# A change to a kernel

A Trainium2 kernel in Tile for eight cores. Each change is traced through the code before it is run; then its result is given, and at the end why.

## The inputs

From the reference program:

~~~python
kernel_name = 'mk_decoder_postln_d1_seqx_r8_94738b'
~~~

The reference program's inputs, by name, type and shape, before any split over the cores:

~~~text
x: bfloat16 [8, 256, 128]
ctx_1024: bfloat16 [8, 512, 128]
L0_attn_Wq: bfloat16 [128, 128]
L0_attn_bq: bfloat16 [128]
L0_attn_Wk: bfloat16 [128, 128]
L0_attn_bk: bfloat16 [128]
L0_attn_Wv: bfloat16 [128, 128]
L0_attn_bv: bfloat16 [128]
L0_attn_Wo: bfloat16 [128, 128]
L0_attn_bo: bfloat16 [128]
L0_xattn_Wq: bfloat16 [128, 128]
L0_xattn_bq: bfloat16 [128]
L0_xattn_Wk: bfloat16 [128, 128]
L0_xattn_bk: bfloat16 [128]
L0_xattn_Wv: bfloat16 [128, 128]
L0_xattn_bv: bfloat16 [128]
L0_xattn_Wo: bfloat16 [128, 128]
L0_xattn_bo: bfloat16 [128]
L0_ffn_router_w: bfloat16 [8, 128]
L0_ffn_gate_w: bfloat16 [8, 352, 128]
L0_ffn_up_w: bfloat16 [8, 352, 128]
L0_ffn_down_w: bfloat16 [8, 128, 352]
~~~

## The kernel

This version passes the check below.

~~~python
import numpy as np
import concourse.bass as bass
import concourse.tile as tile
from concourse import mybir
from concourse.libnrt import PhysicalAddress, get_dma_mask_from_physical, logical_to_physical_core_id
F32 = mybir.dt.float32
BF16 = mybir.dt.bfloat16
F16 = mybir.dt.float16
I32 = mybir.dt.int32
ACT = mybir.ActivationFunctionType
ALU = mybir.AluOpType
AX = mybir.AxisListType
ET = mybir.EngineType
GROUPS = [list(range(8))]
N_TOK = 256
N_CTX = 512
D = 128
H = 16
E = 8
NE = 8
FF = 352
SCALE = float(1.0 / np.sqrt(8.0))
SHIFT1 = -14.0
SHIFT2 = -5.0
EPS = 1e-5
MAGIC = 1594953841.7
RA = -2.2533051957380437
RB = 2.282518791203062
def input_shard_spec():
    ax = ("core_a", "core_b", "hbm")
    return {
        "x": (ax, None, None),
        "ctx_1024": (ax, None, None),
        "L0_ffn_gate_w": (ax, None, None),
        "L0_ffn_up_w": (ax, None, None),
        "L0_ffn_down_w": (ax, None, None),
    }
def kernel(tc, ins, outs):
    nc = tc.nc
    out = outs[0]
    with (
        tc.sbuf_pool(name="cst", bufs=1) as cst,
        tc.sbuf_pool(name="wrk", bufs=2) as wrk,
        tc.psum_pool(name="pmm", bufs=1) as pmm,
        tc.psum_pool(name="pav", bufs=1) as pav,
        tc.psum_pool(name="psc", bufs=3) as psc,
        tc.manual_schedule(engines={ET.PE, ET.Activation, ET.DVE}),
    ):
        def mm_tile(shape, dtype=F32, name="mm"):
            return pmm.tile(shape, dtype, tag="mm", name=name)
        def sc_tile(shape, dtype=F32, name="sc"):
            return psc.tile(shape, dtype, tag="sc", name=name)
        V, S, T, G = nc.vector, nc.scalar, nc.tensor, nc.gpsimd
        a = "L0_attn_"
        b = "L0_xattn_"
        def row(key):
            return ins[key][:].rearrange("(o d) -> o d", o=1)
        def col(key):
            return ins[key][:].rearrange("(p o) -> p o", o=1)
        def c(shape, dtype, name):
            return cst.tile(shape, dtype, name=name)
        x_sb = c([128, 2, D], BF16, "x_sb")
        nc.sync.dma_start(out=x_sb[:], in_=ins["x"][0].rearrange("(p t) d -> p t d", t=2))
        W = {}
        def load_w(eng, key, name):
            W[name] = c([D, D], BF16, name)
            eng.dma_start(out=W[name][:], in_=ins[key][:, :])
        load_w(nc.scalar, a + "Wk", "wk")
        bq_c = c([128, 1], BF16, "bq_c")
        nc.sync.dma_start(out=bq_c[:], in_=col(a + "bq"))
        load_w(nc.scalar, a + "Wq", "wq")
        rw_sb = c([NE, D], BF16, "rw_sb")
        nc.scalar.dma_start(out=rw_sb[:], in_=ins["L0_ffn_router_w"][:, :])
        load_w(nc.sync, a + "Wv", "wv")
        load_w(nc.sync, a + "Wo", "wo")
        ctx_sb = c([128, 4, D], BF16, "ctx_sb")
        nc.sync.dma_start(out=ctx_sb[:], in_=ins["ctx_1024"][0].rearrange("(p t) d -> p t d", t=4))
        load_w(nc.sync, b + "Wk", "wkx")
        load_w(nc.sync, b + "Wq", "wqx")
        load_w(nc.sync, b + "Wv", "wvx")
        S.preload_act_table_set("natural_log_exp_and_others")
        ones = c([128, 128], BF16, "ones")
        V.memset(ones[:], 1.0)
        idb = c([128, 128], BF16, "idb")
        G.memset(idb[:], 1.0)
        G.affine_select(out=idb[:], in_=idb[:], compare_op=ALU.is_equal, fill=0.0, base=0,
                        pattern=[[-1, 128]], channel_multiplier=1)
        ip = c([128, 1], I32, "ip")
        G.iota(ip[:], pattern=[[0, 1]], base=0, channel_multiplier=1)
        idf = c([128, 128], F32, "idf")
        bv_c = c([128, 1], BF16, "bv_c")
        G.dma_start(out=bv_c[:], in_=col(a + "bv"))
        bo_r = c([128, D], BF16, "bo_r")
        V.memset(bo_r[:], 0.0)
        G.dma_start(out=bo_r[0:1, :], in_=row(a + "bo"))
        bqx_r = c([1, D], BF16, "bqx_r")
        G.dma_start(out=bqx_r[:], in_=row(b + "bq"))
        bvx_r = c([128, D], BF16, "bvx_r")
        V.memset(bvx_r[:], 0.0)
        G.dma_start(out=bvx_r[0:1, :], in_=row(b + "bv"))
        rank8 = c([128, NE], F32, "rank8")
        G.iota(rank8[:], pattern=[[-1, NE]], base=NE, channel_multiplier=0, allow_small_or_imprecise_dtypes=True)
        wox = c([128, D], BF16, "wox")
        nc.sync.dma_start(out=wox[:], in_=ins[b + "Wo"][:, :])
        gu_n = c([128, 2, 3, D], BF16, "gu_n")
        dn_n = c([128, 384], BF16, "dn_n")
        V.memset(gu_n[:, :, 2, :], 0.0)
        V.memset(dn_n[:, 352:384], 0.0)
        for k, key in enumerate(("L0_ffn_gate_w", "L0_ffn_up_w")):
            nc.sync.dma_start(
                out=gu_n[:, k, 0:2, :], in_=ins[key][0, 0:256, :].rearrange("(c p) d -> p c d", p=128))
            nc.sync.dma_start(out=gu_n[0:96, k, 2, :], in_=ins[key][0, 256:352, :])
        nc.sync.dma_start(out=dn_n[:, 0:352], in_=ins["L0_ffn_down_w"][0])
        box_c = c([128, 1], BF16, "box_c")
        nc.sync.dma_start(out=box_c[:], in_=col(b + "bo"))
        eps_t = c([128, 1], F32, "eps_t")
        V.memset(eps_t[:], EPS)
        warm = mm_tile([128, 4, 128], name="warm")
        def warm_up(n):
            for i in range(n):
                T.matmul(warm[:, i % 4, :], lhsT=ones[:], rhs=ones[:], start=True, stop=True)
        warm_up(18)
        one0 = c([128, 128], BF16, "one0")
        V.memset(one0[:], 0.0)
        V.memset(one0[0:1, :], 1.0)
        v2 = c([128, 2, D + 1], F32, "v2")
        V.memset(v2[:, :, D:], 1.0)
        v_aug = c([128, 4, H, 32], F16, "v_aug")
        bq_pad = c([128, 4, 4, 4, E], BF16, "bq_pad")
        V.memset(bq_pad[:], 0.0)
        wq_rep = c([128, 4, 4, 4, E], BF16, "wq_rep")
        wk_rep = c([128, 4, 4, 4, E], BF16, "wk_rep")
        def gje(t):
            return t[:].rearrange("p (j g e) -> p g j e", g=4, j=4)
        for src, dst in ((W["wkx"], wk_rep), (W["wqx"], wq_rep)):
            for r in range(4):
                G.tensor_copy(out=dst[:, :, :, r, :], in_=gje(src))
        for r in range(4):
            G.tensor_copy(out=bq_pad[0:1, :, :, r, :], in_=gje(bqx_r))
        G.memset(v_aug[:].rearrange("p t h e -> p (t h e)").bitcast(F32),
                 float(np.array([0x3C003C00], dtype=np.uint32).view(np.float32)[0]))
        p = sc_tile([128, 256], BF16)
        for t in range(2):
            T.transpose(p[:, t * 128:(t + 1) * 128], x_sb[:, t, :], idb[:])
        warm_up(3)
        xT = c([128, 256], BF16, "xT")
        V.tensor_copy(out=xT[:], in_=p[:])
        bq_f = c([128, 1], F32, "bq_f")
        V.tensor_copy(out=bq_f[:], in_=bq_c[:])
        pk = sc_tile([128, 256], name="pk")
        T.matmul(pk[:], lhsT=W["wk"][:], rhs=xT[:], start=True, stop=True)
        pq = sc_tile([128, 256], name="pq")
        T.matmul(pq[:], lhsT=W["wq"][:], rhs=xT[:], start=True, stop=True)
        pv = sc_tile([128, 256], name="pv")
        T.matmul(pv[:], lhsT=W["wv"][:], rhs=xT[:], start=True, stop=True)
        warm_up(3)
        kT = c([128, 256], F32, "kT")
        S.activation(kT[:], pk[:], ACT.Copy)
        qT = c([128, 256], F32, "qT")
        V.tensor_scalar(out=qT[:, 0:128], in0=pq[:, 0:128], scalar1=bq_f[:], scalar2=SCALE, op0=ALU.add, op1=ALU.mult)
        bv_f = c([128, 1], F32, "bv_f")
        V.tensor_copy(out=bv_f[:], in_=bv_c[:])
        V.tensor_scalar(out=qT[:, 128:], in0=pq[:, 128:], scalar1=bq_f[:], scalar2=SCALE, op0=ALU.add, op1=ALU.mult)
        wo_f = c([128, 128], F32, "wo_f")
        V.tensor_copy(out=wo_f[:], in_=W["wo"][:])
        vT = c([128, 256], F32, "vT")
        S.activation(vT[:], pv[:], ACT.Identity, bias=bv_f[:])
        P1 = c([128, 2, 2, 128], F32, "P1")
        def self_scores(t):
            ss = sc_tile([128, 256], name="ss")
            for k in range(2):
                T.matmul(ss[:, k * 128:(k + 1) * 128], lhsT=kT[:, k * 128:(k + 1) * 128],
                         rhs=qT[:, t * 128:(t + 1) * 128], start=True, stop=True)
            return ss
        def self_exp(t, ss):
            S.activation(P1[:, t].rearrange("p a b -> p (a b)"), ss[:], ACT.Exp, bias=SHIFT1)
        ss0 = self_scores(0)
        self_exp(0, ss0)
        rb = c([D, D + NE], BF16, "rb")
        rwl = c([D, NE], BF16, "rwl")
        ra_f = c([128, D + NE], F32, "ra_f")
        box_bc = c([128, 128], BF16, "box_bc")
        woT = c([128, 128], BF16, "woT")
        rsum = c([NE, 1], F32, "rsum")
        rmean = c([NE, 1], F32, "rmean")
        rwc = c([NE, D], F32, "rwc")
        G.tensor_copy(out=rb[:, 0:D], in_=idb[:])
        G.tensor_copy(out=ra_f[:, 0:D], in_=wox[:])
        G.tensor_copy(out=box_bc[:], in_=box_c[:].to_broadcast([128, 128]))
        V.tensor_copy(out=idf[:], in_=idb[:])
        V.tensor_reduce(out=rsum[:], in_=rw_sb[:], axis=AX.X, op=ALU.add)
        V.tensor_scalar(out=rmean[:], in0=rsum[:], scalar1=1.0 / D, scalar2=None, op0=ALU.mult)
        V.tensor_scalar(out=rwc[:], in0=rw_sb[:], scalar1=rmean[:], scalar2=None, op0=ALU.subtract)
        pvp = [sc_tile([128, 128], name="pvp0"), sc_tile([128, 128], name="pvp1")]
        for t in range(2):
            T.matmul(pvp[t][:], lhsT=one0[:], rhs=bo_r[:], start=True, stop=False)
            T.matmul(pvp[t][:], lhsT=vT[:, t * 128:(t + 1) * 128], rhs=wo_f[:], start=False, stop=True)
        V.tensor_copy(out=v2[:, 0, 0:D], in_=pvp[0][:])
        S.activation(v2[:, 1, 0:D], pvp[1][:], ACT.Copy)
        pc = sc_tile([128, 512], BF16, name="pc")
        for t in range(4):
            T.transpose(pc[:, t * 128:(t + 1) * 128], ctx_sb[:, t, :], idb[:])
        cT = c([128, 512], BF16, "cT")
        S.activation(cT[:], pc[:], ACT.Copy)
        def self_out(t, po):
            for k in range(2):
                T.matmul(po[:], lhsT=P1[:, t, k, :], rhs=v2[:, k, :], start=(k == 0), stop=(k == 1))
        def ln_stats(z, name):
            st = wrk.tile([128, 6], F32, tag=name + "st", name=name + "st")
            V.bn_stats(out=st[:], in_=z)
            mv = wrk.tile([128, 2], F32, tag=name + "mv", name=name + "mv")
            V.bn_aggr(out=mv[:], in_=st[:])
            return mv
        def rstd_act(mv, name, eps):
            lnv = wrk.tile([128, 1], F32, tag=name + "ln", name=name + "ln")
            S.activation(lnv[:], mv[:, 1:2], ACT.Ln, bias=eps)
            rs = wrk.tile([128, 1], F32, tag=name + "rs", name=name + "rs")
            S.activation(rs[:], lnv[:], ACT.Exp, scale=-0.5)
            return rs
        def rstd_steps(v, name):
            y = wrk.tile([128, 1], F32, tag=name + "y", name=name + "y")
            V.tensor_scalar(out=y[:].bitcast(I32), in0=v[:].bitcast(I32), scalar1=-0.5, scalar2=MAGIC,
                            op0=ALU.mult, op1=ALU.add)
            yield y
            tt = wrk.tile([128, 1], F32, tag=name + "t", name=name + "t")
            V.scalar_tensor_tensor(out=tt[:], in0=y[:], scalar=v[:], in1=y[:], op0=ALU.mult, op1=ALU.mult)
            yield y
            u = wrk.tile([128, 1], F32, tag=name + "u", name=name + "u")
            V.scalar_tensor_tensor(out=u[:], in0=tt[:], scalar=RA, in1=tt[:], op0=ALU.add, op1=ALU.mult)
            yield y
            r = wrk.tile([128, 1], F32, tag=name + "r", name=name + "r")
            V.scalar_tensor_tensor(out=r[:], in0=u[:], scalar=RB, in1=y[:], op0=ALU.add, op1=ALU.mult)
            yield r
        def rstd_seed(mv, name):
            v = wrk.tile([128, 1], F32, tag=name + "v", name=name + "v")
            V.tensor_scalar(out=v[:], in0=mv[:, 1:2], scalar1=EPS, scalar2=None, op0=ALU.add)
            return v
        l1z, l1m, l1e, l1r = {}, {}, {}, {}
        def run(gen, n=99):
            for _ in range(n):
                if next(gen, "end") == "end":
                    break
        recs = c([128, 34], F32, "recs")
        lims = c([128, 2, 34], F32, "lims")
        G.memset(lims[:, 0, 0:32], 1.0 / 32768.0)
        G.memset(lims[:, 1, 0:32], 20.0)
        G.memset(lims[:, 0, 32:34], 1e-30)
        G.memset(lims[:, 1, 32:34], 1e20)
        def self_ln(t, po):
            z = wrk.tile([128, 128], F32, tag="z1", name="z1")
            V.scalar_tensor_tensor(out=z[:], in0=x_sb[:, t, :], scalar=po[:, D:D + 1], in1=po[:, 0:D],
                                   op0=ALU.mult, op1=ALU.add)
            l1z[t] = z
            yield
            s6 = wrk.tile([128, 6], F32, tag="l1st", name="l1st")
            V.bn_stats(out=s6[:], in_=z[:])
            epsd = recs[:, 32 + t:33 + t]
            V.tensor_scalar(out=epsd, in0=po[:, D:D + 1], scalar1=po[:, D:D + 1], scalar2=EPS,
                            op0=ALU.mult, op1=ALU.mult)
            l1e[t] = epsd
            yield
            mv = wrk.tile([128, 2], F32, tag="l1mv", name="l1mv")
            V.bn_aggr(out=mv[:], in_=s6[:])
            l1m[t] = mv
            yield
        def self_rstd(t):
            v = wrk.tile([128, 1], F32, tag="l1v", name="l1v")
            V.tensor_scalar(out=v[:], in0=l1m[t][:, 1:2], scalar1=l1e[t], scalar2=None, op0=ALU.add)
            yield
            for y in rstd_steps(v, "l1"):
                yield
            l1r[t] = y
        def x1_of(z, mv, rs):
            x1 = wrk.tile([128, 128], F32, tag="x1", name="x1")
            V.tensor_scalar(out=x1[:], in0=z[:], scalar1=mv[:, 0:1], scalar2=rs[:], op0=ALU.subtract, op1=ALU.mult)
            return x1
        x1T = [None, None]
        q_sb = [c([128, 4, 128], BF16, "q%d" % t) for t in range(2)]
        def x1_transposed(t, x1, alloc):
            p = alloc([128, 128])
            T.transpose(p[:], x1[:], idf[:])
            x1_split(t, p)
        def x1_split(t, p):
            xh = c([128, 128], BF16, "x1h%d" % t)
            xl = c([128, 128], BF16, "x1l%d" % t)
            V.tensor_copy(out=xh[:], in_=p[:])
            V.tensor_tensor(out=xl[:], in0=p[:], in1=xh[:], op=ALU.subtract)
            x1T[t] = (xh, xl)
        def q_proj(t, tile_, gs=range(4), first=0, parts=(0, 1, 2)):
            lhs = (bq_pad, wq_rep, wq_rep)
            rhs = (ones,) + x1T[t]
            for i in parts:
                for g in gs:
                    T.matmul(tile_[:, g, :], lhsT=lhs[i][:, g].rearrange("p j r e -> p (j r e)"), rhs=rhs[i][:],
                             start=(i == 0 and g == first), stop=(i == 2), skip_group_check=True)
        def q_split(t, tile_, gs, between=None, eng=None):
            qh = wrk.tile([128, 4, 128], BF16, tag="qh", name="qh")
            if eng is V:
                V.tensor_copy(out=qh[:, gs, :], in_=tile_[:, gs, :])
            else:
                S.activation(qh[:, gs, :], tile_[:, gs, :], ACT.Copy)
            if between is not None:
                run(between, 1)
            V.scalar_tensor_tensor(out=q_sb[t][:, gs, :], in0=qh[:, gs, :], scalar=nmask[:], in1=tile_[:, gs, :],
                                   op0=ALU.mult, op1=ALU.add)
        k_sb = [c([128, N_CTX], BF16, "k%d" % g) for g in range(4)]
        def k_mm(g, pk=None):
            if pk is None:
                pk = sc_tile([128, 512], name="pkx")
            T.matmul(pk[:], lhsT=wk_rep[:, g].rearrange("p j r e -> p (j r e)"), rhs=cT[:], start=True, stop=True)
            return pk
        def k_low(g, kh, pk, cs=slice(0, 512)):
            V.scalar_tensor_tensor(out=k_sb[g][:, cs], in0=kh[:, cs], scalar=nmaskk[:], in1=pk[:, cs],
                                   op0=ALU.mult, op1=ALU.add)
        pr = mm_tile([128, 128], name="pr")
        T.transpose(pr[:, 0:NE], rwc[:], idf[0:NE, 0:NE])
        po0 = pav.tile([128, D + 1], F32, tag="av", name="po0")
        self_out(0, po0)
        nmask = c([128, 1], F32, "nmask")
        nmaskk = c([128, 1], F32, "nmaskk")
        ipb = c([128, 1], I32, "ipb")
        ipk = c([128, 1], I32, "ipk")
        V.tensor_scalar(out=ipb[:], in0=ip[:], scalar1=16, scalar2=None, op0=ALU.bitwise_and)
        V.tensor_scalar(out=ipk[:], in0=ip[:], scalar1=8, scalar2=None, op0=ALU.bitwise_and)
        V.tensor_scalar(out=nmask[:], in0=ipb[:], scalar1=-1.0 / 16, scalar2=None, op0=ALU.mult)
        V.tensor_scalar(out=nmaskk[:], in0=ipk[:], scalar1=-1.0 / 8, scalar2=None, op0=ALU.mult)
        V.tensor_copy(out=rb[:, D:], in_=pr[:, 0:NE])
        pk0 = k_mm(0)
        ss1 = self_scores(1)
        V.tensor_tensor(out=rwl[:], in0=pr[:, 0:NE], in1=rb[:, D:], op=ALU.subtract)
        prw = mm_tile([128, 128], BF16, name="prw")
        T.transpose(prw[:], wox[:], idb[:])
        run(self_ln(0, po0))
        nlow = c([128, 128], BF16, "nlow")
        V.tensor_scalar(out=nlow[:], in0=idb[:], scalar1=nmaskk[:], scalar2=None, op0=ALU.mult)
        V.tensor_copy(out=woT[:], in_=prw[:])
        kh0 = wrk.tile([128, 512], BF16, tag="kh", name="kh")
        S.activation(kh0[:], pk0[:], ACT.Copy)
        rs0 = rstd_act(l1m[0], "l1", l1e[0])
        k_low(0, kh0, pk0, slice(0, 192))
        self_exp(1, ss1)
        x1 = x1_of(l1z[0], l1m[0], rs0)
        k_low(0, kh0, pk0, slice(192, 512))
        pk1 = pav.tile([128, 512], F32, tag="av", name="pk1")
        k_mm(1, pk1)
        prx = mm_tile([128, NE], name="prx")
        T.matmul(prx[:], lhsT=woT[:], rhs=rb[:, D:], start=True, stop=False)
        T.matmul(prx[:], lhsT=woT[:], rhs=rwl[:], start=False, stop=True)
        V.tensor_copy(out=ra_f[:, D:], in_=prx[:])
        p_x1 = sc_tile([128, 128], name="px1")
        pk2 = sc_tile([128, 512], name="pkx")
        pk3 = sc_tile([128, 512], name="pkx")
        kh1 = wrk.tile([128, 512], BF16, tag="kh", name="kh")
        S.activation(kh1[:], pk1[:], ACT.Copy)
        x1_transposed(0, x1, lambda shape: p_x1)
        k_mm(3, pk3)
        k_mm(2, pk2)
        kh3 = wrk.tile([128, 512], BF16, tag="kh", name="kh")
        S.activation(kh3[:], pk3[:], ACT.Copy)
        kh2 = wrk.tile([128, 512], BF16, tag="kh2", name="kh2")
        S.activation(kh2[:], pk2[:], ACT.Copy)
        k_low(1, kh1, pk1)
        pq0 = mm_tile([128, 4, 128], name="pq0")
        q_proj(0, pq0)
        T.matmul(pk2[:], lhsT=nlow[:], rhs=kh2[:], start=False, stop=True, skip_group_check=True)
        pvx = pav.tile([128, 4, 128], F32, tag="av", name="pvx")
        for t in range(4):
            T.matmul(pvx[:, t, :], lhsT=one0[:], rhs=bvx_r[:], start=True, stop=False)
            T.matmul(pvx[:, t, :], lhsT=cT[:, t * 128:(t + 1) * 128], rhs=W["wvx"][:], start=False, stop=True)
        k_low(3, kh3, pk3)
        q_split(0, pq0, slice(0, 1))
        S.activation(k_sb[2][:], pk2[:], ACT.Copy)
        S.activation(v_aug[:, :, :, 0:E], pvx[:].rearrange("p t (h e) -> p t h e", e=E), ACT.Copy)
        q_split(0, pq0, slice(1, 4), eng=V)
        av = [None, None]
        px = {}
        st = [{}, {}]
        def filler(t, g, n):
            if (t, g) not in px:
                px[t, g] = [sc_tile([128, 2, 4, 128], name="psx") for _ in range(2)]
            for i in range(n):
                T.matmul(px[t, g][0][:, 0, i % 4, :], lhsT=ones[:], rhs=ones[:], start=True, stop=True)
        def scores(t, g, mT=None):
            filler(t, g, 0)
            tiles = px[t, g]
            for kc in range(4):
                for j in range(4):
                    h = 4 * j + g
                    if mT is not None:
                        T.matmul(tiles[j // 2][:, j % 2, kc, :], lhsT=sel[:, h:h + 1].to_broadcast([128, 128]),
                                 rhs=mT[:], start=True, stop=False)
                    T.matmul(tiles[j // 2][:, j % 2, kc, :],
                             lhsT=k_sb[g][32 * j:32 * j + 32, kc * 128:(kc + 1) * 128],
                             rhs=q_sb[t][32 * j:32 * j + 32, g, :], start=mT is None, stop=True)
        def exps(t, g, i, bias=SHIFT2):
            P = wrk.tile([128, 2, 4, 128], F16, tag="Px", name="Px", bufs=6)
            S.activation(P[:], px[t, g][i][:], ACT.Exp, bias=bias, scale=SCALE)
            px[t, g][i] = P
        ov = [c([128, 4, 4, E], F32, "ov%d" % t) for t in range(2)]
        avp = {}
        def av_tile(shape, dtype=F32, name="av"):
            return pav.tile(shape, dtype, tag="av", name=name)
        def avs(t, g, alloc=av_tile):
            p = alloc([128, 128], name="avx")
            for kc in range(4):
                for j in range(4):
                    T.matmul(p[32 * j:32 * j + 32, :], lhsT=v_aug[:, kc, 4 * j + g, :],
                             rhs=px[t, g][j // 2][:, j % 2, kc, :], start=(kc == 0), stop=(kc == 3))
            avp[t, g] = p
        tqs = [c([128, 4, 4, 32], F32, "tq%d" % t) for t in range(2)]
        def tq(t, g):
            V.transpose(tqs[t][:, g].rearrange("p a b -> p (a b)"), avp[t, g][:])
        def norm(t, g0, g1):
            k = 16 * t + 4 * g0
            n = g1 - g0
            rec = recs[:, k:k + 4 * n].rearrange("p (g b o) -> p g b o", b=4, o=1)
            V.reciprocal(out=rec, in_=tqs[t][:, g0:g1, :, E:E + 1])
            yield
            V.tensor_tensor(out=ov[t][:, :, g0:g1, :].rearrange("p b g e -> p g b e"), in0=tqs[t][:, g0:g1, :, 0:E],
                            in1=rec.to_broadcast([128, n, 4, E]), op=ALU.mult)
            yield
        def o_T(t):
            st[t]["oT"] = c([128, 128], F32, "oT%d" % t)
            V.transpose(st[t]["oT"][:], ov[t][:].rearrange("p b g e -> p (b g e)"))
        wall = c([128, NE, 6 * 128], BF16, "wall")
        wv4 = wall[:].rearrange("p e (c i) -> p e c i", i=128)
        wall_d = c([128, NE, 384], BF16, "wall_d")
        wm = c([128, 9, 128], BF16, "wm")
        def spread(dst, src):
            with tc.collective(replica_groups=GROUPS, shared_outs=[dst[:]], sems=1) as cc:
                (recv,) = cc.sems
                inc = cc.remote_dma_broadcast_einops(
                    dst[:], src.rearrange("p a b -> p (a b)"), remote_sem=recv, repeat="R p f -> S p R f")
                cc.wait_inc(recv, inc, acquire=[dst[:]])
        def side_gu():
            pg = mm_tile([128, 6, 128], BF16, name="gT")
            for i in range(6):
                T.transpose(pg[:, i, :], gu_n[:, i // 3, i % 3, :], idb[:])
            yield
            V.tensor_copy(out=wm[:, 0:6, :], in_=pg[:])
            spread(wall, wm[:, 0:6, :])
            yield
        def side_dn():
            pd = av_tile([128, 3, 128], BF16, name="dT")
            for i in range(3):
                T.transpose(pd[:, i, :], dn_n[:, i * 128:(i + 1) * 128], idb[:])
            yield
            V.tensor_copy(out=wm[:, 6:9, :], in_=pd[:])
            spread(wall_d, wm[:, 6:9, :])
            yield
        def z_base(t, alloc):
            xh, xl = x1T[t]
            zz = alloc([128, D + NE], name="zz")
            lg = zz[:, D:]
            T.matmul(zz[:], lhsT=box_bc[:], rhs=rb[:], start=True, stop=False)
            T.matmul(zz[:], lhsT=xh[:], rhs=rb[:], start=False, stop=False)
            T.matmul(zz[:], lhsT=xl[:], rhs=rb[:], start=False, stop=False)
            T.matmul(lg, lhsT=box_bc[:], rhs=rwl[:], start=False, stop=False, skip_group_check=True)
            T.matmul(lg, lhsT=xh[:], rhs=rwl[:], start=False, stop=False, skip_group_check=True)
            st[t]["zz"], st[t]["lg"] = zz, lg
        def z_out(t):
            T.matmul(st[t]["zz"][:], lhsT=st[t]["oT"][:], rhs=ra_f[:], start=False, stop=True)
        def route(t):
            zz, lg = st[t]["zz"], st[t]["lg"]
            s6 = wrk.tile([128, 6], F32, tag="l2st", name="l2st")
            V.bn_stats(out=s6[:], in_=zz[:, 0:D])
            mx = wrk.tile([128, 1], F32, tag="mx", name="mx")
            V.tensor_reduce(out=mx[:], in_=lg, axis=AX.X, op=ALU.max)
            yield
            mv = wrk.tile([128, 2], F32, tag="l2mv", name="l2mv")
            V.bn_aggr(out=mv[:], in_=s6[:])
            cand = wrk.tile([128, NE], F32, tag="cand", name="cand")
            V.scalar_tensor_tensor(out=cand[:], in0=lg, scalar=mx[:], in1=rank8[:], op0=ALU.is_equal, op1=ALU.mult)
            yield
            v = rstd_seed(mv, "l2")
            mr = wrk.tile([128, 1], F32, tag="mr", name="mr")
            V.tensor_reduce(out=mr[:], in_=cand[:], axis=AX.X, op=ALU.max)
            yield
            steps = rstd_steps(v, "l2")
            next(steps)
            mask = c([128, NE], BF16, "mask%d" % t)
            V.tensor_scalar(out=mask[:], in0=cand[:], scalar1=mr[:], scalar2=None, op0=ALU.is_equal)
            st[t]["mask"] = mask
            yield
            for y in steps:
                yield
            x2b = c([128, 128], BF16, "x2b%d" % t)
            V.tensor_scalar(out=x2b[:], in0=zz[:, 0:D], scalar1=mv[:, 0:1], scalar2=y[:],
                            op0=ALU.subtract, op1=ALU.mult)
            st[t]["x2"] = x2b
            st[t]["xm"] = c([128, NE, 128], BF16, "xm%d" % t)
        def both(*gens):
            gens = list(gens)
            while gens:
                gens = [q for q in gens if next(q, "end") != "end"]
        def m_T(t, alloc):
            p = alloc([128, NE, 128], BF16, name="mT")
            for e in range(NE):
                T.transpose(p[:, e, :], st[t]["mask"][:, e:e + 1].to_broadcast([128, 128]), idb[:])
            st[t]["mp"] = p
        def x2_T(t, alloc):
            p = alloc([128, 128], BF16, name="x2T")
            T.transpose(p[:], st[t]["x2"][:], idb[:])
            st[t]["x2p"] = p
        def x2_copy(t):
            x2T = c([128, 128], BF16, "x2T%d" % t)
            V.tensor_copy(out=x2T[:], in_=st[t]["x2p"][:])
            st[t]["x2T"] = x2T
        def m_copy(t, i):
            if i == 0:
                st[t]["M"] = c([128, NE, 128], BF16, "M%d" % t)
            S.activation(st[t]["M"][:, 4 * i:4 * i + 4, :], st[t]["mp"][:, 4 * i:4 * i + 4, :], ACT.Copy)
        def xmask(t, i, m, x):
            V.tensor_tensor(out=st[t]["xm"][:, 4 * i:4 * i + 4, :], in0=st[t][m][:, 4 * i:4 * i + 4, :],
                            in1=st[t][x][:, None, :].to_broadcast([128, 4, 128]), op=ALU.mult)
        def gate_up(t, ci, k, tiles, es=range(NE)):
            if "gu" not in st[t]:
                st[t]["gu"] = {}
                st[t]["sg"] = c([128, 384], BF16, "sg%d" % t)
                st[t]["hh"] = c([128, 384], BF16, "hh%d" % t)
            if k == 0 and es[0] == 0:
                st[t]["gu"][ci] = tiles(ci)
            for e in es:
                T.matmul(st[t]["gu"][ci][:, k, :], lhsT=wv4[:, e, 3 * k + ci, :],
                         rhs=st[t]["xm"][:, e, :], start=(e == 0), stop=(e == NE - 1))
        def silu(t, ci):
            S.activation(st[t]["sg"][:, ci * 128:(ci + 1) * 128], st[t]["gu"][ci][:, 0, :], ACT.Silu)
        def hmul(t, ci):
            cs = slice(ci * 128, (ci + 1) * 128)
            V.tensor_tensor(out=st[t]["hh"][:, cs], in0=st[t]["sg"][:, cs], in1=st[t]["gu"][ci][:, 1, :], op=ALU.mult)
        def hmask(t, ci, i):
            if "hm" not in st[t]:
                st[t]["hm"] = c([128, 3, NE, 128], BF16, "hm%d" % t)
            h = st[t]["hh"][:, None, ci * 128:(ci + 1) * 128].to_broadcast([128, 4, 128])
            V.tensor_tensor(out=st[t]["hm"][:, ci, 4 * i:4 * i + 4, :], in0=st[t]["M"][:, 4 * i:4 * i + 4, :], in1=h,
                            op=ALU.mult)
        def y_start(t, alloc):
            if alloc is not None:
                st[t]["y"] = alloc([128, 128], name="y%d" % t)
            T.matmul(st[t]["y"][:], lhsT=st[t]["x2T"][:], rhs=idb[:], start=True, stop=False)
        def down(t, ci, i):
            for e in range(4 * i, 4 * i + 4):
                T.matmul(st[t]["y"][:], lhsT=st[t]["hm"][:, ci, e, :], rhs=wall_d[:, e, ci * 128:(ci + 1) * 128],
                         start=False, stop=(ci == 2 and e == NE - 1))
        mine = c([128, 2, 128], BF16, "mine")
        every = c([128, 8, 2, 128], BF16, "every")
        def ln3(t):
            z3 = st[t]["y"]
            s6 = wrk.tile([128, 6], F32, tag="l3st", name="l3st")
            V.bn_stats(out=s6[:], in_=z3[:])
            yield
            mv = wrk.tile([128, 2], F32, tag="l3mv", name="l3mv")
            V.bn_aggr(out=mv[:], in_=s6[:])
            yield
            v = rstd_seed(mv, "l3")
            yield
            for y in rstd_steps(v, "l3"):
                yield
            V.tensor_scalar(out=mine[:, t, :], in0=z3[:], scalar1=mv[:, 0:1], scalar2=y[:], op0=ALU.subtract, op1=ALU.mult)
            yield
        flag = c([1, 1], I32, "flag")
        def check1():
            cl = wrk.tile([128, 34], F32, tag="cl", name="cl")
            V.tensor_tensor(out=cl[:], in0=recs[:], in1=lims[:, 0, :], op=ALU.max)
            yield
            V.tensor_tensor(out=cl[:], in0=cl[:], in1=lims[:, 1, :], op=ALU.min)
            yield
            ne = wrk.tile([128, 34], F32, tag="ne", name="ne")
            V.tensor_tensor(out=ne[:], in0=cl[:], in1=recs[:], op=ALU.not_equal)
            yield
            bad = c([128, 1], BF16, "bad")
            V.tensor_reduce(out=bad[:], in_=ne[:], axis=AX.X, op=ALU.max)
            st[0]["bad"] = bad
            yield
        def check2():
            p = av_tile([1, 1], name="pbad")
            T.matmul(p[:], lhsT=st[0]["bad"][:], rhs=ones[:, 0:1], start=True, stop=True)
            return p
        sel = c([128, H], BF16, "sel")
        G.tensor_tensor(out=sel[:], in0=idb[:, 0:H], in1=idb[:, H:2 * H], op=ALU.add)
        def again():
            S.preload_act_table_set("natural_log_exp_and_others")
            for t in range(2):
                y = st[t]["y"]
                st[t].clear()
                st[t]["y"] = y
            for t in range(2):
                ps = sc_tile([128, 256])
                T.matmul(ps[:], lhsT=qT[:, t * 128:(t + 1) * 128], rhs=kT[:], start=True, stop=True)
                mx = wrk.tile([128, 1], F32, tag="fmx", name="fmx")
                V.tensor_reduce(out=mx[:], in_=ps[:], axis=AX.X, op=ALU.max)
                nm = wrk.tile([128, 1], F32, tag="fnm", name="fnm")
                V.tensor_scalar(out=nm[:], in0=mx[:], scalar1=-1.0, scalar2=None, op0=ALU.mult)
                P = wrk.tile([128, 256], F32, tag="fP", name="fP")
                S.activation(P[:], ps[:], ACT.Exp, bias=nm[:])
                pt = sc_tile([128, 2, 128])
                for k in range(2):
                    T.transpose(pt[:, k, :], P[:, k * 128:(k + 1) * 128], idf[:])
                V.tensor_copy(out=P1[:, t], in_=pt[:])
                po = sc_tile([128, D + 1])
                self_out(t, po)
                run(self_ln(t, po))
                run(self_rstd(t))
                x1_transposed(t, x1_of(l1z[t], l1m[t], l1r[t]), sc_tile)
                pq = sc_tile([128, 4, 128])
                q_proj(t, pq)
                q_split(t, pq, slice(0, 4), eng=V)
            for t in range(2):
                mx = wrk.tile([128, H], F32, tag="fmh", name="fmh")
                for g in range(4):
                    for j in range(4):
                        ps = sc_tile([128, N_CTX])
                        T.matmul(ps[:], lhsT=q_sb[t][32 * j:32 * j + 32, g, :], rhs=k_sb[g][32 * j:32 * j + 32, :],
                                 start=True, stop=True)
                        h = 4 * j + g
                        V.tensor_reduce(out=mx[:, h:h + 1], in_=ps[:], axis=AX.X, op=ALU.max)
                nm = wrk.tile([128, 128], BF16, tag="fnh", name="fnh")
                V.memset(nm[:], 0.0)
                V.tensor_scalar(out=nm[:, 0:H], in0=mx[:], scalar1=-1.0, scalar2=None, op0=ALU.mult)
                V.scalar_tensor_tensor(out=nm[:, H:2 * H], in0=mx[:], scalar=-1.0, in1=nm[:, 0:H],
                                       op0=ALU.mult, op1=ALU.subtract)
                pt = sc_tile([128, 128], BF16)
                T.transpose(pt[:], nm[:], idb[:])
                mT = wrk.tile([128, 128], BF16, tag="fmT", name="fmT")
                V.tensor_copy(out=mT[:], in_=pt[:])
                px.clear()
                for g in range(4):
                    scores(t, g, mT)
                    for i in range(2):
                        exps(t, g, i, bias=0.0)
                    avs(t, g, sc_tile)
                    tq(t, g)
                run(norm(t, 0, 4))
                o_T(t)
                z_base(t, sc_tile)
                z_out(t)
                run(route(t))
                m_T(t, sc_tile)
                m_copy(t, 0)
                m_copy(t, 1)
                x2_T(t, sc_tile)
                xmask(t, 0, "M", "x2p")
                xmask(t, 1, "M", "x2p")
                x2_copy(t)
            S.preload_act_table_set("silu_and_others")
            for t in range(2):
                for ci in range(3):
                    gate_up(t, ci, 0, gu_tile)
                    gate_up(t, ci, 1, gu_tile)
                    silu(t, ci)
                    hmul(t, ci)
                    hmask(t, ci, 0)
                    hmask(t, ci, 1)
            for t in range(2):
                y_start(t, None)
                for ci in range(3):
                    down(t, ci, 0)
                    down(t, ci, 1)
        def gu_tile(ci):
            return sc_tile([128, 2, 128], name="gu")
        scores(0, 0)
        exps(0, 0, 0)
        exps(0, 0, 1)
        filler(0, 1, 8)
        po1 = mm_tile([128, D + 1], name="po1")
        self_out(1, po1)
        scores(0, 1)
        run(self_ln(1, po1))
        avs(0, 0)
        sg = side_gu()
        run(sg, 1)
        filler(0, 2, 4)
        sr = self_rstd(1)
        run(sr, 1)
        tq(0, 0)
        run(sr)
        exps(0, 1, 0)
        exps(0, 1, 1)
        x1 = x1_of(l1z[1], l1m[1], l1r[1])
        run(sg)
        scores(0, 2)
        p_x1 = av_tile([128, 128], name="px1")
        T.transpose(p_x1[:], x1[:], idf[:])
        x1_split(1, p_x1)
        exps(0, 2, 0)
        exps(0, 2, 1)
        filler(0, 3, 5)
        pq1 = mm_tile([128, 4, 128], name="pq1")
        q_proj(1, pq1, parts=(0,))
        scores(0, 3)
        q_proj(1, pq1, parts=(1, 2))
        q_split(1, pq1, slice(0, 1), eng=V)
        avs(0, 1)
        tq(0, 1)
        q_split(1, pq1, slice(1, 4), eng=V)
        exps(0, 3, 0)
        exps(0, 3, 1)
        scores(1, 0)
        avs(0, 2)
        tq(0, 2)
        exps(1, 0, 0)
        exps(1, 0, 1)
        filler(1, 1, 5)
        avs(0, 3)
        scores(1, 1)
        tq(0, 3)
        run(norm(0, 0, 4))
        o_T(0)
        z_base(0, mm_tile)
        sd = side_dn()
        run(sd, 1)
        z_out(0)
        run(sd)
        exps(1, 1, 0)
        exps(1, 1, 1)
        scores(1, 2)
        avs(1, 0)
        r0 = route(0)
        run(r0, 3)
        tq(1, 0)
        run(r0, 2)
        avs(1, 1)
        exps(1, 2, 0)
        exps(1, 2, 1)
        filler(1, 3, 4)
        scores(1, 3)
        run(r0)
        tq(1, 1)
        x2_T(0, mm_tile)
        m_T(0, sc_tile)
        x2_copy(0)
        avs(1, 2)
        xmask(0, 0, "mp", "x2T")
        tq(1, 2)
        xmask(0, 1, "mp", "x2T")
        z_base(1, mm_tile)
        gate_up(0, 0, 0, gu_tile, range(0, 4))
        run(norm(1, 0, 3))
        exps(1, 3, 0)
        exps(1, 3, 1)
        S.preload_act_table_set("silu_and_others")
        avs(1, 3)
        tq(1, 3)
        run(norm(1, 3, 4))
        o_T(1)
        gate_up(0, 0, 0, gu_tile, range(4, 8))
        gate_up(0, 0, 1, gu_tile)
        silu(0, 0)
        hmul(0, 0)
        m_copy(0, 0)
        m_copy(0, 1)
        gate_up(0, 1, 0, gu_tile)
        z_out(1)
        hmask(0, 0, 0)
        gate_up(0, 1, 1, gu_tile)
        silu(0, 1)
        gate_up(0, 2, 0, gu_tile)
        r1 = route(1)
        run(r1, 4)
        m_T(1, av_tile)
        m_copy(1, 0)
        m_copy(1, 1)
        gate_up(0, 2, 1, gu_tile)
        hmul(0, 1)
        run(r1)
        x2_T(1, mm_tile)
        silu(0, 2)
        hmask(0, 0, 1)
        y_start(0, sc_tile)
        down(0, 0, 0)
        down(0, 0, 1)
        xmask(1, 0, "M", "x2p")
        xmask(1, 1, "M", "x2p")
        x2_copy(1)
        hmul(0, 2)
        ch = check1()
        hmask(0, 1, 0)
        run(ch, 1)
        hmask(0, 1, 1)
        run(ch, 1)
        hmask(0, 2, 0)
        run(ch, 1)
        gate_up(1, 0, 0, gu_tile)
        gate_up(1, 0, 1, gu_tile)
        silu(1, 0)
        hmul(1, 0)
        run(ch, 1)
        hmask(0, 2, 1)
        hmask(1, 0, 0)
        hmask(1, 0, 1)
        gate_up(1, 1, 0, gu_tile)
        gate_up(1, 1, 1, gu_tile)
        silu(1, 1)
        p_bad = check2()
        V.tensor_copy(out=flag[:], in_=p_bad[:])
        down(0, 1, 0)
        down(0, 1, 1)
        hmul(1, 1)
        hmask(1, 1, 0)
        hmask(1, 1, 1)
        gate_up(1, 2, 0, lambda ci: mm_tile([128, 2, 128], name="gu"))
        gate_up(1, 2, 1, None)
        silu(1, 2)
        down(0, 2, 0)
        down(0, 2, 1)
        y_start(1, av_tile)
        hmul(1, 2)
        hmask(1, 2, 0)
        hmask(1, 2, 1)
        down(1, 0, 0)
        down(1, 0, 1)
        down(1, 1, 0)
        down(1, 1, 1)
        down(1, 2, 0)
        down(1, 2, 1)
        rv = nc.values_load(flag[:], engines=(ET.PE, ET.Activation, ET.DVE), min_val=0, max_val=128)
        with tc.If(rv != 0, preferred_fallthrough_block=False):
            again()
        both(ln3(1), ln3(0))
        NODE0 = {r: logical_to_physical_core_id(r, 0) for r in range(8)}
        total = sum(bin(get_dma_mask_from_physical(NODE0[r], NODE0[0])).count("1") for r in range(8))
        with tc.collective(replica_groups=GROUPS, shared_outs=[every[:]], sems=1) as cc:
            for arm in tc.SwitchCoreId([ET.Pool, ET.SP]):
                rank = arm.logical % 8
                dst = logical_to_physical_core_id(arm.logical - rank, arm.node_id_4)
                pa = PhysicalAddress.from_phys(dst, node_id=arm.node_id_4)
                cc.remote_dma(every[:, rank], mine[:], remote_sem=cc.sems[0], pid=pa.pnc, routing_id=pa.rid,
                              dma_engine_mask=get_dma_mask_from_physical(arm.pa.phys, dst))
                if rank == 0:
                    cc.wait_inc(cc.sems[0], total, acquire=[every[:]])
                    nc.sync.dma_start(out=out[:, :, :].rearrange("b (p t) d -> p b t d", t=2), in_=every[:])
~~~

## The check

Each version is built for the chip and then run in the instruction-level simulator with its race detector on. The run must end, and the outputs must be finite and agree with the reference within bounds. A version can fail by a data race, a semaphore race, a deadlock, NaN or inf, wrong values, a read of memory that it has not written, or a refusal by the build. The simulator fills memory that was never written with NaN and refuses most reads of bytes that still belong to an earlier tile. Tile gives a tile its slot at its first write; tiles of one tag take their slots in the order in which the code first writes them, while other ready work may be reordered; a deadlock over slots is found when the kernel is built. The race detector takes semaphore waits and drains, with what follows from them, as order. Queue order serves between TensorE's matmuls and transposes, except in the row-tile case below; on another engine it does not order a compute instruction's write after an earlier compute instruction's read, whatever the distance. It also counts as data races, when nothing orders them, two engines on one PSUM bank and 32-partition quadrant, reads included; two matmuls from different row tiles of one tiling mode into one bank and quadrant; and two Pool instructions in which different Q7 cores both read or both write the same 16 partitions, the cores being counted from each operand's start partition. A wait on an engine's compute instruction covers its earlier compute instructions. Most reads of SBUF or PSUM bytes last written under another tensor's name are refused, padding included.

## Change 1, to the kernel above

~~~diff
--- before.py
+++ after.py
@@ -48,8 +48,14 @@
     ):
         def mm_tile(shape, dtype=F32, name="mm"):
             return pmm.tile(shape, dtype, tag="mm", name=name)
-        def sc_tile(shape, dtype=F32, name="sc"):
-            return psc.tile(shape, dtype, tag="sc", name=name)
+        turn = [0]
+        held = []
+        def sc_tile(shape, dtype=F32, name="sc", slot=None):
+            k = turn[0] % 3 if slot is None else slot
+            if k in held:
+                k = (k + 1) % 3
+            turn[0] = k + 1
+            return psc.tile(shape, dtype, tag="sc%d" % k, name=name, bufs=1)
         V, S, T, G = nc.vector, nc.scalar, nc.tensor, nc.gpsimd
         a = "L0_attn_"
         b = "L0_xattn_"
@@ -380,11 +386,11 @@
                 px[t, g] = [sc_tile([128, 2, 4, 128], name="psx") for _ in range(2)]
             for i in range(n):
                 T.matmul(px[t, g][0][:, 0, i % 4, :], lhsT=ones[:], rhs=ones[:], start=True, stop=True)
-        def scores(t, g, mT=None):
+        def scores(t, g, mT=None, js=range(4)):
             filler(t, g, 0)
             tiles = px[t, g]
             for kc in range(4):
-                for j in range(4):
+                for j in js:
                     h = 4 * j + g
                     if mT is not None:
                         T.matmul(tiles[j // 2][:, j % 2, kc, :], lhsT=sel[:, h:h + 1].to_broadcast([128, 128]),
@@ -579,6 +585,7 @@
         sel = c([128, H], BF16, "sel")
         G.tensor_tensor(out=sel[:], in0=idb[:, 0:H], in1=idb[:, H:2 * H], op=ALU.add)
         def again():
+            held.append(first13)
             S.preload_act_table_set("natural_log_exp_and_others")
             for t in range(2):
                 y = st[t]["y"]
@@ -656,8 +663,8 @@
                 for ci in range(3):
                     down(t, ci, 0)
                     down(t, ci, 1)
-        def gu_tile(ci):
-            return sc_tile([128, 2, 128], name="gu")
+        def gu_tile(ci, slot=None):
+            return sc_tile([128, 2, 128], name="gu", slot=slot)
         scores(0, 0)
         exps(0, 0, 0)
         exps(0, 0, 1)
@@ -719,22 +726,25 @@
         run(r0, 3)
         tq(1, 0)
         run(r0, 2)
+        px[1, 3] = [sc_tile([128, 2, 4, 128], name="psx")]
+        first13 = turn[0] % 3
+        scores(1, 3, js=(0, 1))
         avs(1, 1)
         exps(1, 2, 0)
         exps(1, 2, 1)
-        filler(1, 3, 4)
-        scores(1, 3)
+        m_T(0, lambda shape, dtype, name: sc_tile(shape, dtype, name, slot=first13))
         run(r0)
         tq(1, 1)
         x2_T(0, mm_tile)
-        m_T(0, sc_tile)
+        px[1, 3].append(sc_tile([128, 2, 4, 128], name="psx", slot=(first13 + 1) % 3))
+        scores(1, 3, js=(2, 3))
         x2_copy(0)
         avs(1, 2)
         xmask(0, 0, "mp", "x2T")
+        xmask(0, 1, "mp", "x2T")
         tq(1, 2)
-        xmask(0, 1, "mp", "x2T")
+        gate_up(0, 0, 0, lambda ci: gu_tile(ci, (first13 + 2) % 3))
         z_base(1, mm_tile)
-        gate_up(0, 0, 0, gu_tile, range(0, 4))
         run(norm(1, 0, 3))
         exps(1, 3, 0)
         exps(1, 3, 1)
@@ -743,13 +753,12 @@
         tq(1, 3)
         run(norm(1, 3, 4))
         o_T(1)
-        gate_up(0, 0, 0, gu_tile, range(4, 8))
         gate_up(0, 0, 1, gu_tile)
         silu(0, 0)
         hmul(0, 0)
         m_copy(0, 0)
         m_copy(0, 1)
-        gate_up(0, 1, 0, gu_tile)
+        gate_up(0, 1, 0, lambda ci: gu_tile(ci, (first13 + 1) % 3))
         z_out(1)
         hmask(0, 0, 0)
         gate_up(0, 1, 1, gu_tile)
@@ -766,7 +775,7 @@
         x2_T(1, mm_tile)
         silu(0, 2)
         hmask(0, 0, 1)
-        y_start(0, sc_tile)
+        y_start(0, lambda shape, name: sc_tile(shape, name=name, slot=first13))
         down(0, 0, 0)
         down(0, 0, 1)
         xmask(1, 0, "M", "x2p")
~~~

### Trace

1. Hunks in order.
 - `sc_tile`: the tag "sc" with 3 bufs becomes tags sc0, sc1, sc2 with `bufs=1`, picked by `turn`, with an optional `slot` and a `held` list.
 - `scores`: gains `js`.
 - `again`: appends `first13` to `held`.
 - `gu_tile`: gains `slot`.
 - Main sequence: px[1,3] is allocated in two parts; `filler(1, 3, 4)` goes; m_T(0) moves ahead of `run(r0)` and x2_T(0); the second `xmask` moves before tq(1,2); the two halves of gate_up(0,0,0) become one call at a fixed slot.
 - gate_up(0,1,0) and y_start(0) get fixed slots.

2. Space. The largest tile of each tag is psx, [128,2,4,128] F32, 4096 bytes or two banks. Rotation gives every tag a psx, so 3 × 2 = 6 banks, plus one for pmm and one for pav. The sum is 8, the number the Trainium skill's PSUM page gives per partition. The `bufs=` keyword on a tile call is already used for "Px".

3. Slots by hand, from turn 0: p 0, pk 1, pq 2, pv 0, ss0 1, pvp0 2, pvp1 0, pc 1, pk0 2, ss1 0, p_x1 1, pk2 2, pk3 0. Then px00 1,2; px01 0,1; px02 2,0; px03 1,2; px10 0,1; px11 2,0; px12 1,2. The turn is then 3.

4. Can a fixed slot wait for something behind it in the early part? PE, ACT and DVE keep code order.
 - pv waits for the xT copy, ss0 for the kT copy, pvp0 for both qT writes, pvp1 for vT, pc for self_exp(0), pk0 for the copy of pvp0, ss1 for the copy of pvp1, p_x1 for cT. All stand earlier in the code.
 - pk3 is written before pk2, but they now sit in different tags: slot 0 waits for `self_exp(1, ss1)`, slot 2 for both `k_low(0, ...)` calls. Both are earlier.
 - px00 waits for x1_split(0) and for `S.activation(k_sb[2][:], pk2[:], ACT.Copy)`, both earlier.

5. The middle rotation. px01 needs pk3 (k_low(3)) and px00[0] (exps(0,0,0)). The filler on px02[0] needs exps(0,0,1), and px02[1] needs exps(0,1,0), which precedes `scores(0, 2)`. px03 needs exps(0,1,1) and exps(0,2,0). px10, px11 and px12 repeat this one step on. Every release comes from an earlier ACT instruction, so no cycle forms here.

6. The new px[1,3]. `px[1, 3] = [sc_tile(...)]` takes k = 0 and leaves turn = 1, so `first13` = 1. Despite its name that is not the slot of px13[0], but the next one. Does that break the arithmetic? px13[0] in slot 0 follows px11[1], released by exps(1,1,1). m_T(0) at slot 1 follows px12[0], released by exps(1,2,0). px13[1] at slot (1+1)%3 = 2 follows px12[1], released by exps(1,2,1). All are earlier in code, so the value is the useful one.

7. Is the partial list indexed safely? With js (0,1), `tiles[j // 2]` is index 0. `filler(t, g, 0)` finds the key and allocates nothing. The append comes before js (2,3), which use index 1. exps and avs on (1,3) come after both.

8. Row tiles in one bank. j selects the row tile at partition 32j and also the bank: j%2 within tile j//2. Through kc 0 to 3 each bank receives only one row tile. px11[1] held rows of j 2 and 3 in slot 0 before j 0 and 1 arrive, but an ACT read and the release separate them. The removed filler wrote columns that later start=True matmuls overwrote; nothing read its values.

9. m_T(0) before `run(r0)`: is the mask there? The route generator makes `mask` before its fourth yield; 3 + 2 = 5 yields have run. The lambda takes (shape, dtype, name), as m_T calls it. Its output is 8 × 128 BF16 = 2048 bytes, one bank. The full `run(r0)` then sets x2 and xm before x2_T and xmask use them.

10. gate_up(0,0,0) at slot (1+2)%3 = 0 follows px13[0], whose reader exps(1,3,0) stands later in code. Does PE hang? PE stops at gate_up until ACT runs exps(1,3,0). That needs scores(1,3) j 0 and 1, earlier on PE, and a Px buffer: it is the 15th P, following the 9th, read by avs(1,0), also earlier. On ACT nothing lies between exps(1,2,1) and exps(1,3,0). ACT does not depend on the stalled gate_up, so the wait ends.

11. The other inputs of that gate_up: both xmasks precede tq(1,2) on DVE, and they need mp and x2T, written by PE before scores(1,3) js (2,3). That scores call waits only for exps(1,2,1). avs(1,2) needs tq(1,1), which precedes x2_copy on DVE. tq(1,2) needs avs(1,2), ahead of gate_up on PE. `wall` comes from side_gu, far earlier. No cycle.

12. Groups in the gu bank: k = 0 runs e 0 to 7 to its stop, then k = 1 starts in the same bank. The Trainium skill's PSUM page says first_mm clears bits, not data, so the finished k = 0 sums stay for silu. `es[0] == 0` still holds with range(8).

13. The tail. Turn is 1 after gu(0,0). gu(0,1) at slot 2 follows px13[1], released by exps(1,3,1), earlier. Turn 3. gu(0,2) takes slot 0, after hmul(0,0). y0 at slot 1 follows mp, whose last reader is m_copy(0,1), earlier. Turn 2. gu(1,0) takes slot 2, after hmul(0,1); gu(1,1) takes slot 0, after hmul(0,2). gu(1,2) is an mm tile. Slot 1 is untouched until ln3(0).

14. `again`: held = [1], turn = 1, so picks run 2, 0, 2, 0. Would a third live tile be needed? ps and pt, then po after the Exp read of ps; the px pair takes both slots, avx follows exps; zz, mT, x2T: x2T replaces zz, whose last reader is in route. The gu tiles alternate, the first two after the last readers of mT and x2T, each later one after an earlier hmul. At most two are live. y0 stays in slot 1 and y1 in pav, where `again` allocates nothing. `first13` is bound before `again()` is called.

15. PSUM sharing between engines: mp is read by DVE xmask and ACT m_copy, gu by ACT silu and DVE hmul. Each pair is within one tile, where Tile orders same-bank accesses of two engines. Different slots are different banks, so y0's matmuls cannot meet gu reads.

16. Weighing: the riskiest new access is gate_up(0,0,0) taking the slot of px13[0] before its reader is issued in code. It closes because `exps(1, 3, 0)` depends only on PE work ahead of that gate_up. No stale read, bank conflict or space excess was found. The forecast is a pass, the residual doubt being slot order in the build.

Verdict before the run: it passes the check (chance of passing: 88 in 100).

### Result

The version passed the check.

## Why change 1 passed

A near version deadlocked:

~~~text
concourse.bass_interp.DeadlockException: Deadlock detected!
Tile sc_1128 (needed by I-1129, InstMatmult from kernel.py::592) is waiting for a slot of tag 'sc1' of pool 'psc' (bufs=1); all of that tag's slots are held by y0_977.
If the tiles on a line above must be live at the same time, raise bufs= for their tag or give some of them another tag.
Core 0, ins I-1131, InstTensorReduce from kernel.py::594 deadlocked waiting for instruction I-1129, InstMatmult from kernel.py::592 to complete in instruction I-1131
Core 0, ins I-1133, InstTensorScalarPtr from kernel.py::596 deadlocked waiting for instruction I-1131, InstTensorReduce from kernel.py::594 to complete in instruction I-1133
[cut]
~~~

From that version to this one:

~~~diff
--- before.py
+++ after.py
@@ -50,6 +50,9 @@
             return pmm.tile(shape, dtype, tag="mm", name=name)
         turn = [0]
+        held = []
         def sc_tile(shape, dtype=F32, name="sc", slot=None):
             k = turn[0] % 3 if slot is None else slot
+            if k in held:
+                k = (k + 1) % 3
             turn[0] = k + 1
             return psc.tile(shape, dtype, tag="sc%d" % k, name=name, bufs=1)
@@ -583,4 +586,5 @@
         G.tensor_tensor(out=sel[:], in0=idb[:, 0:H], in1=idb[:, H:2 * H], op=ALU.add)
         def again():
+            held.append(first13)
             S.preload_act_table_set("natural_log_exp_and_others")
             for t in range(2):
~~~

The likeliest place to break is the fallback `again()`, not the reordered main path. y0 is written early by `y_start(0, ...)` with `slot=first13`. In code order px[1,3][0] takes slot 0 and leaves `turn` at 1, so `first13` is 1 and y0 sits in sc1. It is still read by `ln3(0)`, after the `tc.If`.

With `bufs=1` per tag, any tile of sc1 first written in `again()` must wait for a release that comes only after the block. On entry `turn` is again 1 (gu(1,1) took slot 0, and gu(1,2) is an mm tile), so the first `ps` would choose sc1. The near version lacks `held`, and its message says so: tile `sc_1128` waits for tag 'sc1', "held by y0_977". The stuck reduce and scalar instruction are likely `mx` and `nm`.

`held.append(first13)` together with `if k in held: k = (k + 1) % 3` turns that choice into 2, and later picks alternate 0, 2. Two slots suffice, since each third tile follows the first one's last reader. The rule, one live tile per one-buffer tag, comes from the message and the code.

On the main path, slot 0 for gate_up(0,0,0) is freed by `exps(1, 3, 0)`, which waits on PE only for work ahead of that gate_up.

On a chip. No chip run of this version is shown, and a pass in the simulator leaves that open.

The trace in hindsight. The forecast was right. Step 14 decided it: held = [1], turn = 1, picks 2, 0, and y0 left alone in slot 1; the near version's message confirms that sc1 is where it would block. Recounted and correct: first13 = 1, 6 + 1 + 1 banks, five yields, the 15th P reusing the 9th.

Step 5 is false in "Every release comes from an earlier ACT instruction": px01[0] in slot 0 also waits for `k_low(3, kh3, pk3)`, a `V.scalar_tensor_tensor`, as that step itself says; it is earlier in code, so the conclusion holds. Step 11 is false in "mp and x2T, written by PE before scores(1,3) js (2,3)": PE writes mp and x2p there, while the x2T that `xmask` reads is copied from x2p by `x2_copy(0)` on DVE, after that scores call in code; the copy still precedes both xmasks on DVE, so no cycle follows.

The pass settles step 16's doubt about slot order in the build. No step rested on left-out lines.

To carry over. When a pool's rotating buffers become one-buffer tags chosen by a counter, work out the counter on entry to a conditional block, and check that no tile inside it draws the tag of a tile that is live until after the block.
